# A change to a kernel

A Trainium2 kernel in raw Bass. Each change is traced through the code before it is run; then its result is given, and at the end why.

## The inputs

From the reference program:

~~~python
kernel_name = 'mk_macaron_d1_jaxref_r4_4d23a0'
_drawn_inputs = setup_inputs
def setup_inputs(seed: int=0):
    np.random.seed(seed)
    _w = jnp.asarray
    def _L0_attn_setup():
        import jax, jax.numpy as jnp
        import numpy as np
        EPS = 1e-08
        key = jax.random.key(seed)
        k0, k1, k2, k3 = jax.random.split(key, 4)
        B, S, D = (8, 512, 256)
        scale = 1.0 / np.sqrt(D)
        x = jax.random.normal(k0, (B, S, D), dtype=jnp.float32)
        Wq = jax.random.normal(k1, (D, D), dtype=jnp.float32) * scale
        Wk = jax.random.normal(k2, (D, D), dtype=jnp.float32) * scale
        Wv = jax.random.normal(k3, (D, D), dtype=jnp.float32) * scale
        return {'x': x, 'Wq': Wq, 'Wk': Wk, 'Wv': Wv}
    _L0_attn_in = _L0_attn_setup()
    def _L0_ffn_setup():
        import jax, jax.numpy as jnp
        import numpy as np
        D_MODEL = 256
        H_SHARED = 512
        H_ROUTED = 256
        N_EXPERTS = 8
        TOP_K = 2
        key = jax.random.key(seed)
        ks = jax.random.split(key, 8)
        B, T = (2, 512)
        sc_d = 1.0 / np.sqrt(D_MODEL)
        sc_hs = 1.0 / np.sqrt(H_SHARED)
        sc_hr = 1.0 / np.sqrt(H_ROUTED)
        return {'x': jax.random.normal(ks[0], (B, T, D_MODEL), dtype=jnp.float32), 'router_w': jax.random.normal(ks[1], (N_EXPERTS, D_MODEL), dtype=jnp.float32) * sc_d, 'router_bias': jnp.zeros((N_EXPERTS,), dtype=jnp.float32), 'sw1': jax.random.normal(ks[2], (D_MODEL, H_SHARED), dtype=jnp.float32) * sc_d, 'sw3': jax.random.normal(ks[3], (D_MODEL, H_SHARED), dtype=jnp.float32) * sc_d, 'sw2': jax.random.normal(ks[4], (H_SHARED, D_MODEL), dtype=jnp.float32) * sc_hs, 'ew1': jax.random.normal(ks[5], (N_EXPERTS, D_MODEL, H_ROUTED), dtype=jnp.float32) * sc_d, 'ew2': jax.random.normal(ks[6], (N_EXPERTS, H_ROUTED, D_MODEL), dtype=jnp.float32) * sc_hr}
    _L0_ffn_in = _L0_ffn_setup()
    _d = {'L0_attn_x': _L0_attn_in['x'], 'L0_attn_Wq': _L0_attn_in['Wq'], 'L0_attn_Wk': _L0_attn_in['Wk'], 'L0_attn_Wv': _L0_attn_in['Wv'], 'L0_ffn_router_w': _L0_ffn_in['router_w'], 'L0_ffn_router_bias': _L0_ffn_in['router_bias'], 'L0_ffn_sw1': _L0_ffn_in['sw1'], 'L0_ffn_sw3': _L0_ffn_in['sw3'], 'L0_ffn_sw2': _L0_ffn_in['sw2'], 'L0_ffn_ew1': _L0_ffn_in['ew1'], 'L0_ffn_ew2': _L0_ffn_in['ew2']}
    _x0 = _d['L0_attn_x']
    _d['L0_attn_x'] = jax.random.normal(jax.random.fold_in(jax.random.key(seed), 1), (8, 1024, 256), dtype=_x0.dtype)
    del _x0
    return _d
def setup_inputs(seed=0):
    import zlib
    import numpy as np
    out = dict(_drawn_inputs(seed))
    spreads = {'L0_ffn_router_bias': (0.0, 0.1)}
    factors = {}
    for name, (base, spread) in spreads.items():
        noise = np.random.default_rng([zlib.crc32(name.encode()), seed]).standard_normal(out[name].shape)
        drawn = base * np.exp(spread * noise) if base else spread * noise
        out[name] = jnp.asarray(drawn.astype(out[name].dtype))
    for name, factor in factors.items():
        out[name] = (out[name] * factor).astype(out[name].dtype)
    return out
~~~

## The kernel

This version passes the check below. Parts that the changes do not touch are left out, as marked.

~~~python
from contextlib import ExitStack
import numpy as np
import concourse.bass as bass
from concourse import mybir
F32 = mybir.dt.float32
F32R = mybir.dt.float32r
BF16 = mybir.dt.bfloat16
I32 = mybir.dt.int32
ALU = mybir.AluOpType
ACT = mybir.ActivationFunctionType
AX = mybir.AxisListType
P = 128
B, S, D = 8, 1024, 256
TOKENS = B * S
TILES = TOKENS // P
J = 4
CH = TILES // J
N = J * P
KD = D // P
FS = 512
M = FS // P
E, TOPK = 8, 2
HR = 256
BR = 2 * P
CAP = TOKENS + BR
ROW = D + 8
PAIRS = (TOPK * TOKENS + E * (BR - 1)) // BR
# ... lines 28 to 33 stand in the diff
NF = D // 2
HM = NF - 1
TINY = 1e-30
DVE_A, DVE_T, POOL_T, ACT_T = 86, 22, 20, 8
C_ID, C_TRI, C_ONE, C_RESE, C_RESJ = 0, 128, 256, 384, 416
C_BASE, C_STEP, C_COL, C_END = 448, 456, 464, 465
def constants():
# ... lines 41 to 62 left out
    tok = (TOPK * (p[:, None] + P * np.arange(TILES)[None, :])).astype(np.float32)
# ... lines 64 to 66 left out
    return {"c_main": c, "c_sign": sign, "c_fwd": fwd, "c_inv": inv, "c_tok": tok, "c_fill": fill}
class Tally:
    def __init__(self, eng, sem):
        self.eng, self.sem, self.n, self.reg = eng, sem, 0, 0
    def link(self, ins):
        self.n += 1
        ins.then_inc(self.sem, 1)
    def settle(self):
        self.eng.wait_ge(self.sem, self.reg + self.n)
# ... lines 76 to 90 left out
def inside(c, n):
    return not isinstance(c, int) or 0 <= c < n
def atleast(eng, sem, value):
    if not isinstance(value, int) or value > 0:
        eng.wait_ge(sem, value)
def build(nc, x, wq, wk, wv, rw, rb, sw1, sw3, sw2, ew1, ew2, c_main, c_fwd, c_inv, c_tok, c_fill, c_sign, out):
    ctx = ExitStack()
    with ctx:
        def sb(name, shape, dt):
            return ctx.enter_context(nc.sbuf_tensor(name, shape, dt))
        def sem(name):
            return ctx.enter_context(nc.semaphore(name))
        lists = nc.dram_tensor("lists", (E * CAP + SPARE, ROW), F32, kind="Internal").ap()
        results = nc.dram_tensor("results", (2 * TOKENS + 2 * SPARE, D), F32, kind="Internal").ap()
        X = sb("X", [P, TILES, D], F32)
        EW = {(w, h): sb(f"ew{w}_{h}", [P, E * KD * HR], F32R) for w in (1, 2) for h in "hl"}
        gates = sb("gates", [P, 2, TILES], F32)
        cst = sb("cst", [P, C_END], F32)
        tok = sb("tok", [P, TILES], F32)
        hist = sb("hist", [P, CH, E], F32)
        tri_b = sb("tri_b", [P, P], BF16)
        ones_b = sb("ones_b", [P, P], BF16)
        carry = sb("carry", [P, E], F32)
        table = sb("table", [1, 2 * PAIRS + E], I32)
        st = sb("st", [P, 2, J, 6], F32)
        mv = sb("mv", [P, 2, J, 2], F32)
        rstd = sb("rstd", [P, 2, J], F32)
        shift = sb("shift", [P, 2, J], F32)
        rstd_1 = sb("rstd_1", [P, TILES], F32)
        shift_a = sb("shift_a", [P, TILES], F32)
        plus_1 = sb("plus_1", [P, 2, J], F32)
        RW = {h: sb(f"rw{h}", [P, KD, E], F32R) for h in "hl"}
        neg_one = sb("neg_one", [P, J], F32)
        half_neg = sb("half_neg", [P, J], F32)
# ... lines 125 to 130 stand in the diff
        region_at = (nc.sbuf_base + 31) // 32 * 32
        region_size = (nc.sbuf_usable_end - region_at) // 32 * 32 - 32
        sb("region", [P, region_size], mybir.dt.uint8)
        cursor = {}
        def place(phase, name, shape, dt, at=None):
# ... lines 136 to 143 left out
        SW = {(w, h): place("a", f"sw{w}{h}", [P, 2 * FS], F32R) for w in (1, 3, 2) for h in "hl"}
        rows = place("a", "rows", [P, 2, J, ROW], F32)
        small = place("a", "small", [P, 14, J, E], F32)
        XT = {h: place("a", f"xt{h}", [P, 2, KD, N], F32R) for h in "hl"}
        gate_u = place("a", "gate_u", [P, 2, N], F32)
        sig_t = place("a", "sig_t", [E, N], F32)
        U = {h: place("a", f"u{h}", [P, M, N], F32R) for h in "hl"}
        tail_at = where["ul"] + 4 * M * N + 4 * 2 * J * (NF + 1) // 2
# ... lines 152 to 156 left out
        raw_sw = [{1: place("w", "raw_sw1", [P, 2 * FS], F32, where["rows"]),
                   3: place("w", "raw_sw3", [P, 2 * FS], F32, where["rows"] + 4 * 2 * FS),
                   2: place("w", "raw_sw2", [P, 2 * FS], F32, where["gate_u"])}]
        raw_sw.append({1: raw_sw[0][1], 3: raw_sw[0][3],
                       2: place("w", "raw_sw2_again", [P, 2 * FS], F32, where["rows"] + 2 * 4 * 2 * FS)})
# ... lines 162 to 172 left out
        at = [where["xth"] + (6 + i) * 4 * KD * HR for i in range(2)] + [where["sig_t"], where["ul"] + 4 * M * N]
# ... lines 174 to 180 left out
        SQ = place("t", "sq", [P, 2 * J, D], F32)
# ... lines 182 to 192 left out
        bank = ctx.enter_context(nc.psum_tensor("bank", [P, 8, 512], F32))
        def apart(eng):
            eng.sem_inc(s_passed, 1)
        s_passed = sem("passed")
        s_const, s_small, s_raw, s_raw_e = sem("const_in"), sem("small_ok"), sem("raw_in"), [sem("raw_e1"), sem("raw_e2")]
        s_whi, s_wlo, s_ehi, s_elo, s_rps = sem("w_hi"), sem("w_lo"), sem("e_hi"), sem("e_lo"), sem("router_w_ps")
        s_spare, s_mat, s_inv, s_mps, s_mhi, s_mlo = sem("spare_rows"), sem("mat_in"), sem("inv_in"), sem("mat_ps"), sem("mat_hi"), sem("mat_lo")
        s_x = [sem("x_in0"), sem("x_in1")]
        s_var, s_rstd = sem("var_ok"), sem("rstd_ok")
        s_xn, s_tps, s_xh, s_xl = sem("xn_ok"), sem("xt_ps"), sem("xt_h"), sem("xt_l")
        s_rt, s_rsig = sem("router_ps"), sem("router_sig")
        s_logit, s_prob, s_mask, s_rank, s_slot = (sem("logits"), sem("prob_ok"), sem("mask_ok"), sem("rank_ps"),
                                                   sem("slots_ok"))
# ... lines 206 to 211 stand in the diff
        s_bps, s_bh, s_bl, s_mm1, s_gelu = sem("xb_ps"), sem("xb_h"), sem("xb_l"), sem("h1_ps"), sem("gelu_ok")
        s_goal, s_w1h, s_w1l, s_hh, s_hl, s_yps, s_yok = sem("goal_ok"), sem("w1_h"), sem("w1_l"), sem("ht_h"), sem("ht_l"), sem("y_ps"), sem("y_ok")
        s_ysc = [sem(f"y_out{i}") for i in range(4)]
        s_yg, s_comb, s_txn, s_full, s_atp, s_ah, s_al = (sem("yg_in"), sem("combined"), sem("a_xn"), sem("shift_added"),
                                                         sem("a_xt_ps"), sem("a_xt_h"), sem("a_xt_l"))
        s_kps, s_vps, s_qps, s_cps, s_ptp = sem("k_ps"), sem("v_ps"), sem("q_ps"), sem("c_ps"), sem("p_t_ps")
        s_ksq, s_kev, s_ksum, s_root = sem("k_squares"), sem("k_out"), sem("k_sum"), sem("inverse")
        s_vused, s_kvd, s_px, s_cused = sem("v_used"), sem("kv_done"), sem("prefix_ok"), sem("c_used")
        s_qev, s_qsum = sem("q_out"), sem("q_sum")
        s_pc, s_p, s_ph, s_aps, s_aout = sem("p_sums"), sem("p_ok"), sem("p_h"), sem("a_ps"), sem("a_out")
        s_act = sem("act_chain")
        s_f = [sem(f"f_in{i}") for i in range(4)]
        s_fc, s_store = sem("f_combined"), sem("stored")
        s_dve, s_pool = sem("dve_chain"), sem("pool_chain")
# ... lines 226 to 231 left out
        def _(sp):
            sp.dma_start(cst[:], c_main).then_inc(s_const, 16)
            sp.dma_start(tok[:], c_tok).then_inc(s_const, 16)
            def shared_weights(layer):
                for w, src in ((1, sw1), (3, sw3), (2, sw2)):
                    k = KD if w != 2 else M
# ... lines 238 to 248 left out
            def load_x(c, par, half):
                atleast(sp, s_x[par], half * 16)
                sp.dma_start(X[:, bass.ds(c * J, J), :], x_d[:, bass.ds(c * J, J), :]).then_inc(s_x[par], 16)
            run_steps(sp, load_x, 0, 2, CH, CH, 2)
            def phase_b(layer):
                sp.wait_ge(s_ends, layer + 1)
                for e in range(E):
                    end = sp.value_load(table[0:1, 2 * PAIRS + e:2 * PAIRS + e + 1], min_val=e * CAP,
                                        max_val=e * CAP + TOKENS)
                    sp.dma_start(lists[bass.ds(end, BR), :], fill[e * BR:(e + 1) * BR, :]).then_inc(s_tail, 16)
# ... lines 259 to 261 left out
                for h in range(2):
                    sp.wait_ge(s_scat[h], J * 16 * CH * (layer + 1))
# ... lines 264 to 271 left out
                def last_part(n, slot, q):
# ... lines 273 to 278 left out
                    if inside(n - LOAD - 4, tiles):
                        sp.wait_ge(s_fc, n - (LOAD + 3) + EARLY * J * layer)
                        apart(sp)
                        if layer and slot == 3:
                            c = q - (LOAD // 4 + 1)
                            sp.dma_start(out_d[:, bass.ds(c * J, J), :], X[:, bass.ds(c * J, J), :]).then_inc(s_store, 16)
# ... lines 285 to 298 left out
            for c in range(EARLY, CH):
                atleast(sp, s_comb, c - EARLY)
# ... lines 301 to 307 left out
        def _(pool):
            ch = Tally(pool, s_pool)
            def rstd_of(q, count, chunk=None):
                pool.wait_ge(s_var, count)
                apart(pool)
                ch.link(pool.tensor_scalar(rstd[:, q, :], mv[:, q, :, 1], LN_EPS, 1.0, ALU.add, ALU.mult))
                ch.link(pool.tensor_tensor(shift[:, q, :], mv[:, q, :, 0], neg_one[:], ALU.mult))
# ... lines 315 to 317 left out
                if chunk is None:
                    pool.tensor_tensor(shift[:, q, :], shift[:, q, :], rstd[:, q, :], ALU.mult).then_inc(s_rstd, 1)
                else:
                    ch.link(pool.tensor_tensor(shift[:, q, :], shift[:, q, :], rstd[:, q, :], ALU.mult))
                    apart(pool)
                    ch.link(pool.tensor_scalar(plus_1[:, q, :], rstd[:, q, :], 1.0, 1.0, ALU.add, ALU.mult))
                    ch.settle()
                    apart(pool)
                    ch.link(pool.tensor_copy(rstd_1[:, bass.ds(chunk * J, J)], plus_1[:, q, :]))
                    pool.tensor_copy(shift_a[:, bass.ds(chunk * J, J)], shift[:, q, :]).then_inc(s_rstd, 1)
            def steps_a(layer):
                g0, v0 = CH * layer, 2 * CH * layer
                def step(s, par, half):
                    if inside(s + 3, CH):
                        rstd_of(1 - par, s + (v0 + 4))
# ... lines 333 to 342 stand in the diff
                                    apart(pool)
                                    ch.link(pool.tensor_scalar(number, number, 1.0, 1.0, ALU.add, ALU.mult))
                                ch.settle()
                                apart(pool)
                                for j in (2 * h, 2 * h + 1):
# ... lines 348 to 354 stand in the diff
                    pool.wait_ge(s_yok, n + (PAIRS * layer + 1))
                    apart(pool)
                    for blk in range(2):
                        pool.indirect_dma_start(
                            out=results,
                            out_offset=bass.IndirectOffsetOnAxis(ap=goal[:, u, blk:blk + 1], axis=0),
                            in_=YB[:, u % 4, blk, :], in_offset=None).then_inc(s_ysc[u % 4], 16)
                    if layer == 0 and isinstance(n, int) and n in (PAIRS - 5, PAIRS - 3):
# ... lines 363 to 368 left out
            def attention(s, par, half, meanwhile=None):
                prev, now, far = inside(s - 1, CH), inside(s, CH), inside(s + 2, CH)
                def power_sum(lo):
                    part = SQ[:, lo:lo + J]
                    return pool.tensor_tensor(part[:, :, 1:NF], part[:, :, 1:NF], part[:, :, NF + 1:], ALU.add)
                if now:
                    pool.wait_ge(s_ksq, s + 1)
                    power_sum(0).then_inc(s_ksum, 1)
                if prev:
                    pool.wait_ge(s_kvd, s)
                    atleast(pool, s_cps, s - 1)
                    if par == 1:
                        ch.link(pool.tensor_tensor(PX[:, 1, :], KV[:, 0, :], KV[:, 1, :], ALU.add))
                        ch.settle()
                        ch.link(pool.tensor_tensor(PX[:, 2, :], PX[:, 1, :], KV[:, 2, :], ALU.add))
                        ch.settle()
                        pool.tensor_tensor(PX[:, 3, :], PX[:, 2, :], KV[:, 3, :], ALU.add).then_inc(s_px, 1)
                    else:
                        ch.link(pool.tensor_tensor(PX[:, 0, :], PX[:, 3, :], KV[:, 0, :], ALU.add))
                        ch.settle()
                        ch.link(pool.tensor_tensor(PX[:, 1, :], PX[:, 0, :], KV[:, 1, :], ALU.add))
                        ch.settle()
                        pool.tensor_tensor(PX[:, 2, :], PX[:, 1, :], KV[:, 2, :], ALU.add).then_inc(s_px, 1)
# ... lines 392 to 398 left out
                if prev:
# ... lines 400 to 407 left out
                    pool.tensor_tensor(fq[:, :, hi], fq[:, :, hi], RB[:, J:, 1:NF], ALU.mult).then_inc(s_p, 1)
# ... lines 409 to 414 left out
        def _(act):
            def copy(o, i):
                return act.activation(o, i, ACT.Copy)
            def shared_weights(layer):
                act.wait_ge(s_raw, 128 + 48 * layer)
                for w in (1, 3, 2):
                    copy(SW[w, "h"][:], raw_sw[layer][w][:]).then_inc(s_whi, 1)
            def router_weights():
                act.wait_ge(s_rps, 1)
                copy(RW["h"][:], bank[:, 7, 0:KD * E].rearrange("p (k e) -> p k e", k=KD)).then_inc(s_whi, 1)
            def steps_a(layer):
                g0, v0 = CH * layer, 2 * CH * layer
                def sigmoid_gate(s, m):
                    n = s * M + (g0 * M + m)
                    act.wait_ge(s_hps, n + 1)
                    atleast(act, s_ul, n - 1)
                    act.activation(gate_u[:, m % 2, :], bank[:, 2 + 2 * (m % 2), :], ACT.Sigmoid).then_inc(s_sig, 1)
                def high_u(s, m):
                    n = s * M + (g0 * M + m)
                    act.wait_ge(s_u, n + 1)
                    if m == 0:
                        atleast(act, s_ops, s * 2 + 2 * g0)
                    copy(U["h"][:, m, :], gate_u[:, m % 2, :]).then_inc(s_uh, 1)
                def step(s, par, half):
                    now, nxt, far = inside(s, CH), inside(s + 1, CH), inside(s + 2, CH)
                    if now:
                        high_u(s, 0)
                        high_u(s, 1)
                        sigmoid_gate(s, 2)
                    if nxt:
                        act.wait_ge(s_rt, s + (g0 + 2))
                        atleast(act, s_logit, s + (g0 + 1))
                        act.activation(sig_t[:], bank[0:E, 6, :], ACT.Sigmoid).then_inc(s_rsig, 1)
# ... lines 448 to 453 stand in the diff
                        copy(prob[:].rearrange("p j e -> p (j e)"), bank[:, 7, 0:J * E]).then_inc(s_prob, 1)
                    if far:
                        act.wait_ge(s_rstd, s + (v0 + 3))
                        for h in range(2):
                            atleast(act, s_scat[h], s * 64 + 64 * (g0 + 1) if now else 64 * g0)
                        for j in range(J):
                            ins = act.activation(rows[:, par, j, 0:D],
                                                 X[:, bass.ds((s + 2) * J + j, 1), :].rearrange("p a d -> p (a d)"),
                                                 ACT.Identity, bias=shift[:, par, j:j + 1], scale=rstd[:, par, j:j + 1])
                        ins.then_inc(s_xn, 1)
                    if now:
                        high_u(s, 3)
                    if nxt:
                        sigmoid_gate(s + 1, 0)
                        sigmoid_gate(s + 1, 1)
# ... lines 469 to 474 stand in the diff
            def expert_weights():
                for w in (1, 2):
                    act.wait_ge(s_raw_e[w - 1], 16)
                    raw = raw_ew[w][:].rearrange("p e k n -> p (e k n)")
                    for i in range(0, E * KD * HR, 1024):
                        copy(EW[w, "h"][:, i:i + 1024], raw[:, i:i + 1024]).then_inc(s_ehi, 1)
            def phase_b(layer):
                p0 = PAIRS * layer
                def rows_high(s, u):
                    act.wait_ge(s_bps, s + (p0 + 3))
                    atleast(act, s_mm1, s + (p0 - 1))
                    copy(XBT["h"][:, (u + 2) % 4].rearrange("p k b t -> p (k b t)"),
                         bank[:, 1 - u % 2, :]).then_inc(s_bh, 1)
                def weight_high(s, u):
                    e = act.value_load(table[0:1, bass.ds(s + (PAIRS + 2), 1)], min_val=0, max_val=E - 1)
                    atleast(act, s_mm1, s + p0)
                    copy(W1["h"][:, (u + 2) % 3], EW[1, "h"][:].rearrange("p (e n) -> p e n", e=E)[:, bass.ds(e, 1), :]
                         .rearrange("p a n -> p (a n)")).then_inc(s_w1h, 1)
                def step(s, u, q):
                    par = u % 2
                    if isinstance(s, int) and s < 0:
                        weight_high(s, u)
                        rows_high(s, u)
                    elif inside(s + 2, PAIRS):
                        rows_high(s, u)
                        weight_high(s, u)
                    if inside(s, PAIRS):
                        act.wait_ge(s_mm1, s + (p0 + 1))
                        atleast(act, s_hl, s + (p0 - 1))
                        act.activation(HB[:, par], bank[:, 2 + par, :], ACT.Gelu).then_inc(s_gelu, 1)
                        act.wait_ge(s_gelu, s + (p0 + 1))
                        atleast(act, s_yps, s + (p0 - 3))
                        copy(HT["h"][:, u % 4].rearrange("p m t -> p (m t)"), HB[:, par]).then_inc(s_hh, 1)
                    if layer == 0 and isinstance(s, int) and s == PAIRS - 2:
# ... lines 509 to 512 left out
                    if layer and inside(s - SHIFT, TILES):
                        if isinstance(s, int) and s == SHIFT:
                            act.wait_ge(s_xout, 4 * CH)
                        xt = X[:, bass.ds(s - SHIFT, 1), :].rearrange("p a d -> p (a d)")
                        act.activation(xt, xt, ACT.Identity,
                                       bias=shift_a[:, bass.ds(s - SHIFT, 1)]).then_inc(s_full, 1)
                act.wait_ge(s_table, layer + 1)
                act.wait_ge(s_hps, M * CH * (layer + 1))
# ... lines 521 to 528 left out
            def attention(s, par, half):
                prev, now, nxt, far = inside(s - 1, CH), inside(s, CH), inside(s + 1, CH), inside(s + 2, CH)
                part = slice(0 if now else J, 2 * J if prev else J)
                power, inverse = SQ[:, part, 0:NF + 1], RB[:, part]
                kq_ps = bank[:, 2:4, :].rearrange("p b (j d) -> p (b j) d", j=2)
                if now:
# ... lines 535 to 537 left out
                    copy(FK[:], kq_ps).then_inc(s_kev, 1)
# ... lines 539 to 546 left out
                if inside(s - 2, CH):
                    act.wait_ge(s_ptp, s - 1)
                    atleast(act, s_aps, s * 2 - 4)
                    copy(VT[:], bank[:, 0:2, :]).then_inc(s_ph, 1)
# ... lines 551 to 559 left out
                if nxt:
# ... lines 561 to 563 left out
                    copy(XA["h"][:], bank[:, 0:2, :]).then_inc(s_ah, 1)
# ... lines 565 to 578 left out
            def attention_weights(n, i):
                for k in range(KD):
                    act.wait_ge(s_mps, 2 * n + k + 1)
                    copy(WF["h"][:, k, i, :], bank[:, WEIGHT_BANK[i] + k, 0:D]).then_inc(s_mhi, 1)
# ... lines 583 to 586 left out
            copy(XA["h"][:], bank[:, 0:2, :]).then_inc(s_ah, 1)
# ... lines 588 to 607 left out
        def _(pe):
            def three(o, a, b, first, last):
                pe.matmul(o, a("h"), b("h"), start=first, stop=False)
                pe.matmul(o, a("h"), b("l"), start=False, stop=False)
                return pe.matmul(o, a("l"), b("h"), start=False, stop=last)
# ... lines 613 to 620 left out
            def steps_a(layer):
                g0 = CH * layer
# ... lines 623 to 649 left out
                def ranks(c, par):
                    g = c + g0
# ... lines 652 to 658 left out
                def hidden(c, par, m):
                    n = c * M + (g0 * M + m)
                    atleast(pe, s_u, n - 1)
                    for w, o in ((1, 2 + 2 * (m % 2)), (3, 3 + 2 * (m % 2))):
                        for k in range(KD):
                            ins = three(bank[:, o, :], lambda h: SW[w, h][:, k * FS + m * P:k * FS + (m + 1) * P],
                                        lambda h: XT[h][:, par, k, :], k == 0, k == KD - 1)
                    ins.then_inc(s_hps, 1)
                def down(c, par, half):
                    g = c + g0
                    if half == 0:
                        pe.wait_ge(s_ul, g * M + M)
                        if inside(c + 1, CH):
                            pe.wait_ge(s_rsig, g + 2)
                        atleast(pe, s_xout, g * 2)
                    elif inside(c + 2, CH):
                        pe.wait_ge(s_xl, g + 3)
                    for i in range(2):
                        j = 2 * half + i
                        for m in range(M):
                            ins = three(bank[:, 6 if half == 0 else 0, i * D:(i + 1) * D],
# ... lines 680 to 685 stand in the diff
                        ins = pe.transpose(bank[0:1, 7, 256 + i * PAIRS:256 + (i + 1) * PAIRS], blocks[0:PAIRS, i:i + 1],
                                           ident[0:PAIRS, 0:PAIRS])
                    ins.then_inc(s_trow, 1)
                def step(s, par, half):
                    now, nxt, far = inside(s, CH), inside(s + 1, CH), inside(s + 2, CH)
                    if now:
                        hidden(s, par, 2)
                    if nxt:
                        router(s + 1, 1 - par)
                    if now:
                        hidden(s, par, 3)
                    if isinstance(s, int) and s == CH - 1:
                        table_rows()
                    if nxt:
                        probabilities(s + 1, 1 - par)
                        hidden(s + 1, 1 - par, 0)
                        hidden(s + 1, 1 - par, 1)
# ... lines 703 to 709 stand in the diff
                return step
            def attention_weights(i):
                for m in range(KD):
                    for k in range(KD):
                        ins = pe.matmul(bank[:, WEIGHT_BANK[i] + m, 0:D], raw_w[i][:, k, m * P:(m + 1) * P],
# ... lines 715 to 721 left out
            def phase_b(layer):
                p0 = PAIRS * layer
                def load_expert(s, par):
                    pe.reg_load(offset[par], table[0:1, bass.ds(s + PAIRS, 1)])
                def weights_at(par):
                    return pe.snap(offset[par], min_val=0, max_val=E - 1)
                def expert(w, h, e, lo, n):
                    v = EW[w, h][:].rearrange("p (e n) -> p e n", e=E)
                    return v[:, bass.ds(e, 1), lo:lo + n].rearrange("p a n -> p (a n)")
                def step(s, u, q):
                    par = u % 2
                    if inside(s + 2, PAIRS):
# ... lines 734 to 741 stand in the diff
                                                   XB[:, slot, blk, k * P:(k + 1) * P], ident)
                        ins.then_inc(s_bps, 1)
# ... lines 744 to 749 stand in the diff
                        atleast(pe, s_gelu, s + (p0 - 1))
                        for m in range(KD):
                            for k in range(KD):
                                ins = three(bank[:, 2 + par, m * BR:(m + 1) * BR],
# ... lines 754 to 759 left out
                    if inside(s - 2, PAIRS):
                        pe.wait_ge(s_hl, s + (p0 - 1))
                        atleast(pe, s_yok, s + (p0 - 3))
                        for blk in range(2):
                            for m in range(KD):
                                ins = three(bank[:, 6 + par, blk * D:(blk + 1) * D],
# ... lines 766 to 768 left out
                    if layer == 0 and isinstance(s, int) and s == PAIRS - 1:
# ... lines 770 to 773 left out
                    if layer == 0 and isinstance(s, int) and s == PAIRS:
                        pe.wait_ge(s_txn, 1)
                        transposed(XN_FIRST[0])
                    if layer == 0 and isinstance(s, int) and s == PAIRS + 1:
# ... lines 778 to 782 left out
            def attention(s, par, half):
                prev, now, nxt, old = inside(s - 1, CH), inside(s, CH), inside(s + 1, CH), inside(s - 2, CH)
# ... lines 785 to 859 left out
        def _(dve):
# ... lines 861 to 873 left out
            def shared_weights(layer):
                if layer:
                    dve.wait_ge(s_kvd, CH)
                for i, w in enumerate((1, 3, 2)):
                    dve.wait_ge(s_whi, 4 * layer + i + 1)
                    low(SW[w, "l"][:], raw_sw[layer][w][:], SW[w, "h"][:]).then_inc(s_wlo, 1)
# ... lines 880 to 884 left out
            def steps_a(layer):
                g0 = CH * layer
# ... lines 887 to 893 left out
                def route(c):
# ... lines 895 to 920 left out
                    dve.tensor_tensor_scan(inc_b[:, 1].rearrange("p e j -> p (e j)"), res_j,
                                           slotv.rearrange(flat), 0.0, ALU.mult, ALU.add).then_inc(s_mask, 1)
                def gate(c):
                    ch.settle()
                    for k in range(TOPK):
                        ch.link(dve.tensor_tensor(prod2[:, k], pick2[:, k], prob[:], ALU.mult))
                    ch.settle()
                    ch.link(dve.tensor_reduce(gsum[:, 0:2 * J].rearrange("p (k j) -> p k j", k=2), prod2, AX.X, ALU.add))
                    ch.settle()
                    ch.link(dve.tensor_tensor(gsum[:, 8:12], gsum[:, 0:J], gsum[:, J:2 * J], ALU.add))
                    ch.settle()
                    ch.link(dve.tensor_scalar(gsum[:, 12:16], gsum[:, 8:12], GATE_EPS, 0.5, ALU.is_gt, ALU.mult))
                    ch.link(dve.tensor_scalar(gsum[:, 16:20], gsum[:, 8:12], GATE_EPS, None, ALU.add))
                    ch.settle()
                    ch.link(dve.reciprocal(gsum[:, 16:20], gsum[:, 16:20]))
                    ch.link(dve.tensor_scalar(gsum[:, 20:24], gsum[:, 12:16], -1.0 / TOPK, 0.5 / TOPK,
                                              ALU.mult, ALU.add))
                    ch.settle()
                    ch.link(dve.tensor_tensor(gsum[:, 16:20], gsum[:, 16:20], gsum[:, 12:16], ALU.mult))
                    ch.settle()
                    for k in range(TOPK):
                        ch.link(dve.tensor_tensor(gsum[:, 4 * k:4 * k + 4], gsum[:, 4 * k:4 * k + 4], gsum[:, 16:20],
                                                  ALU.mult))
                    ch.settle()
                    for k in range(TOPK):
                        ins = dve.tensor_tensor(gates[:, k, bass.ds(c * J, J)], gsum[:, 4 * k:4 * k + 4],
                                                gsum[:, 20:24], ALU.add)
                        if k == 0:
                            ch.link(ins)
                    ins.then_inc(s_gated, 1)
# ... lines 951 to 970 left out
                def hidden(s, m):
# ... lines 972 to 976 left out
                    dve.tensor_tensor(gu, gu, bank[:, 3 + 2 * (m % 2), :], ALU.mult).then_inc(s_u, 1)
                def low_u(s, m):
                    n = s * M + (g0 * M + m)
                    dve.wait_ge(s_uh, n + 1)
                    low(U["l"][:, m, :], gate_u[:, m % 2, :], U["h"][:, m, :]).then_inc(s_ul, 1)
# ... lines 982 to 984 left out
                def block_table():
# ... lines 986 to 996 left out
                    ch.link(dve.tensor_scalar(whole, used, float(BR - 1), None, ALU.add))
# ... lines 998 to 1003 left out
                    ch.link(dve.tensor_tensor(at[:, 0:G].rearrange(groups, e=E), begun[:, 0:G].rearrange(groups, e=E),
                                              bc(base.unsqueeze(1), [P, CH, E]), ALU.add))
                    ch.settle()
                    ch.link(dve.tensor_tensor_scan(cum[:, 1:1 + G], ones_f, used, 0.0, ALU.mult, ALU.add))
                    ch.settle()
                    ch.link(dve.tensor_tensor(at[:, 0:G], at[:, 0:G], cum[:, 0:G], ALU.subtract))
                    ch.link(dve.tensor_scalar(at[:, G:G + 1], cum[:, G:G + 1], -1.0, float(E * CAP), ALU.mult, ALU.add))
# ... lines 1011 to 1013 left out
                    ch.link(dve.tensor_tensor(prod[:, 0:G].rearrange(groups, e=E), past[:, 0:G].rearrange(groups, e=E),
                                              bc(cst[:, C_STEP:C_STEP + E].unsqueeze(1), [P, CH, E]), ALU.mult))
                    ch.settle()
                    ch.link(dve.tensor_tensor(jump[:, 0:G], jump[:, 0:G], past[:, 0:G], ALU.mult))
                    ch.link(dve.tensor_reduce(blocks[:, 1:2], prod[:, 0:G], AX.X, ALU.add))
                    ch.settle()
                    ch.link(dve.tensor_reduce(blocks[:, 0:1], jump[:, 0:G], AX.X, ALU.add))
                    ch.settle()
                    dve.tensor_tensor(blocks[:, 0:1], blocks[:, 0:1], col, ALU.add).then_inc(s_tcol, 1)
                def table_out():
                    dve.wait_ge(s_trow, layer + 1)
                    dve.tensor_copy(table[:, 0:2 * PAIRS], bank[0:1, 7, 256:256 + 2 * PAIRS]).then_inc(s_table, 1)
                def step(s, par, half):
                    now, nxt, far = inside(s, CH), inside(s + 1, CH), inside(s + 2, CH)
                    if isinstance(s, int) and s == CH - 1:
                        block_table()
# ... lines 1030 to 1035 stand in the diff
                    if inside(s + 3, CH):
                        if layer == 0:
                            dve.wait_ge(s_x[1 - par], half * 16 + 32 + 16 * par)
                            apart(dve)
                        stats(s + 3, 1 - par)
                    if now:
# ... lines 1042 to 1046 left out
                        if isinstance(s, int) and s == CH - 1:
                            table_out()
                    if nxt:
                        route(s + 1)
                    if now:
                        low_u(s, 3)
                    if nxt:
                        hidden(s + 1, 0)
                        places(s + 1, 1 - par)
                        if isinstance(s, int) and s + 2 == CH:
                            expert_ends()
                        hidden(s + 1, 1)
# ... lines 1059 to 1066 stand in the diff
                    ch.link(dve.memset(rows[:, par, :, D:ROW], 0.0))
                ch.link(dve.tensor_copy(carry[:], cst[:, C_BASE:C_BASE + E]))
                ch.settle()
                return step
            def phase_b(layer):
                p0 = PAIRS * layer
                dve.wait_ge(s_table, layer + 1)
                dve.wait_ge(s_hps, M * CH * (layer + 1))
# ... lines 1075 to 1079 left out
                def weight_low(s, u):
                    e = dve.value_load(table[0:1, bass.ds(s + (PAIRS + 2), 1)], min_val=0, max_val=E - 1)
                    atleast(dve, s_mm1, s + p0)
                    dve.tensor_copy(W1["l"][:, (u + 2) % 3], EW[1, "l"][:].rearrange("p (e n) -> p e n", e=E)
                                    [:, bass.ds(e, 1), :].rearrange("p a n -> p (a n)")).then_inc(s_w1l, 1)
                def step(s, u, q):
                    par, slot = u % 2, (u + 2) % 4
                    if isinstance(s, int) and s < 0:
                        weight_low(s, u)
                        rows_low(s, u)
                    elif inside(s + 2, PAIRS):
# ... lines 1091 to 1096 left out
                    if inside(s - 2, PAIRS):
                        dve.wait_ge(s_yps, s + (p0 - 1))
                        atleast(dve, s_ysc[slot], (q * 3 + ((u + 2) // 4 - 1)) * 32 + YW[slot] * layer)
# ... lines 1100 to 1102 left out
                def last_tile(s, u, q):
                    t, slot = s - ADD, (u + 12 - ADD % 12) % 4
                    xt = X[:, bass.ds(t, 1), :].rearrange("p a d -> p (a d)")
# ... lines 1106 to 1137 left out
            def attention(s, par, half, meanwhile=None):
                prev, now, nxt, far = inside(s - 1, CH), inside(s, CH), inside(s + 1, CH), inside(s + 2, CH)
                lo, hi = slice(1, NF), slice(NF + 1, D)
                if inside(s - 3, CH):
                    dve.wait_ge(s_txn, s - 2)
                    for h in range(2):
                        dve.wait_ge(s_aps, s * 2 + (h - 5))
                        apart(dve)
                        for i in range(2):
                            t = s * J + (2 * h + i - 3 * J)
                            xt = X[:, bass.ds(t, 1), :].rearrange("p a d -> p (a d)")
# ... lines 1149 to 1151 left out
                if prev:
# ... lines 1153 to 1156 left out
                    dve.tensor_tensor(KV[:, :, hi], FK[:, :, hi], RB[:, 0:J, 1:NF], ALU.mult).then_inc(s_kvd, 1)
                step_next = meanwhile() if meanwhile else None
                if far and isinstance(s, int) and s + 2 >= EARLY:
                    c = s + 2
                    dve.wait_ge(s_yg, (c - EARLY) * 16 + 16)
                    for k in range(TOPK):
                        for j in range(J):
                            t = c * J + j
                            xt = X[:, bass.ds(t, 1), :].rearrange("p a d -> p (a d)")
# ... lines 1166 to 1177 left out
                if now:
# ... lines 1179 to 1185 left out
                    dve.tensor_tensor(FK[:], FK[:], v_ps, ALU.mult).then_inc(s_vused, 1)
# ... lines 1187 to 1193 left out
                if prev:
# ... lines 1195 to 1201 left out
                    dve.tensor_tensor(fq, c_ps, fq, ALU.mult).then_inc(s_cused, 1)
# ... lines 1203 to 1246 left out
~~~

## The check

Each version is built for the chip and then run in the instruction-level simulator with its race detector on. The run must end, and the outputs must be finite and agree with the reference within bounds. A version can fail by a data race, a semaphore race, a deadlock, NaN or inf, wrong values, a read of memory that it has not written, or a refusal by the build. The simulator fills memory that was never written with NaN and refuses most reads of bytes that still belong to an earlier tile. The race detector takes semaphore waits and drains, with what follows from them, as order. Queue order serves between TensorE's matmuls and transposes, except in the row-tile case below; on another engine it does not order a compute instruction's write after an earlier compute instruction's read, whatever the distance. It also counts as data races, when nothing orders them, two engines on one PSUM bank and 32-partition quadrant, reads included; two matmuls from different row tiles of one tiling mode into one bank and quadrant; and two Pool instructions in which different Q7 cores both read or both write the same 16 partitions, the cores being counted from each operand's start partition. A wait on an engine's compute instruction covers its earlier compute instructions. Most reads of SBUF or PSUM bytes last written under another tensor's name are refused, padding included.

## Change 1, to the kernel above

~~~diff
--- before.py
+++ after.py
@@ -28,6 +28,7 @@
 SPARE = E * BR
 WAY, LOAD, ADD, SHIFT = 10, 20, 19, 8
 EARLY = 12
+LAST_BANK = [6, 2, 3, 7]
 WEIGHT_BANK = [2, 4, 6]
 TURNS = [(PAIRS - i + 3) // 4 for i in range(4)]
 LN_EPS, FFT_EPS, GATE_EPS = 1e-5, 1e-8, 1e-9
@@ -125,6 +126,7 @@
         bias_r = sb("bias_r", [P, J, E], F32)
         fft_eps = sb("fft_eps", [P, 1], F32)
         tiny = sb("tiny", [P, 1], F32)
+        warm = sb("warm", [P, 1], F32)
         ident = cst[:, C_ID:C_ID + P]
         tri_f = cst[:, C_TRI:C_TRI + P]
         ones_f = cst[:, C_ONE:C_ONE + P]
@@ -206,6 +208,7 @@
         s_hps, s_sig, s_u, s_uh, s_ul = sem("h_ps"), sem("sig_ok"), sem("u_ok"), sem("u_hi"), sem("u_lo")
         s_ops, s_xout, s_gated = sem("o_ps"), sem("x_out"), sem("gates_ok")
         s_scat = [sem("scattered0"), sem("scattered1")]
+        s_again = sem("rows_again")
         s_ends, s_tcol, s_trow, s_table, s_tail = (sem("ends_ok"), sem("table_col"), sem("table_ps"), sem("table_ok"),
                                                    sem("tail_rows"))
         s_xb = [sem(f"xb_in{i}") for i in range(4)]
@@ -333,10 +336,17 @@
                     if inside(s + 1, CH):
                         c, g, q = s + 1, s + (g0 + 1), 1 - par
                         pool.wait_ge(s_slot, g + 1)
+                        final = isinstance(c, int) and c == CH - 1
                         for k in range(TOPK):
+                            part = 1 - q if final and k else q
                             for h in range(2):
-                                atleast(pool, s_scat[h], g * 64 + 32 * k)
-                                number = rows[:, q, 2 * h:2 * h + 2, D:D + 1]
+                                number = rows[:, part, 2 * h:2 * h + 2, D:D + 1]
+                                if part != q:
+                                    pool.wait_ge(s_again, layer + 1)
+                                    ch.link(pool.tensor_copy(number, tok[:, bass.ds(c * J + 2 * h, 2)].unsqueeze(2)))
+                                    ch.settle()
+                                else:
+                                    atleast(pool, s_scat[h], g * 64 + 32 * k)
                                 if k == 0:
                                     ch.link(pool.tensor_copy(number, tok[:, bass.ds(c * J + 2 * h, 2)].unsqueeze(2)))
                                 else:
@@ -348,7 +358,7 @@
                                     pool.indirect_dma_start(
                                         out=lists,
                                         out_offset=bass.IndirectOffsetOnAxis(ap=slots[:, q, k, j:j + 1], axis=0),
-                                        in_=rows[:, q, j, :], in_offset=None).then_inc(s_scat[h], 16)
+                                        in_=rows[:, part, j, :], in_offset=None).then_inc(s_scat[h], 16)
                 return step
             def phase_b(layer):
                 def step(n, u, q):
@@ -448,6 +458,8 @@
                     if now:
                         high_u(s, 2)
                         sigmoid_gate(s, 3)
+                        if not nxt:
+                            act.activation(warm[:], tiny[:], ACT.Gelu)
                     if nxt:
                         act.wait_ge(s_logit, s + (g0 + 2))
                         atleast(act, s_gated, s + (g0 + 1))
@@ -469,6 +481,10 @@
                     if far:
                         act.wait_ge(s_tps, s + (g0 + 3))
                         copy(XT["h"][:, par, :, :], bank[:, 0:2, :]).then_inc(s_xh, 1)
+                    if nxt and not far:
+                        for h in range(2):
+                            act.wait_ge(s_scat[h], 64 * (g0 + CH - 1))
+                        copy(rows[:, par, :, 0:D], rows[:, 1 - par, :, 0:D]).then_inc(s_again, 1)
                 act.wait_ge(s_wlo, 4 + 3 * layer)
                 act.wait_ge(s_elo, 8)
                 return step
@@ -680,6 +696,21 @@
                                         lambda h: U[h][:, m, j * P:(j + 1) * P],
                                         lambda h: SW[2, h][:, m * D:(m + 1) * D], m == 0, m == M - 1)
                     ins.then_inc(s_ops, 1)
+                def last_down():
+                    g = CH - 1 + g0
+                    pe.wait_ge(s_xout, g * 2)
+                    pe.wait_ge(s_u, g * M + 3)
+                    for parts in ((0, 1, 2), (3,)):
+                        pe.wait_ge(s_ul, g * M + parts[-1] + 1)
+                        for half in range(2):
+                            for i in range(2):
+                                j = 2 * half + i
+                                for m in parts:
+                                    ins = three(bank[:, LAST_BANK[j], 0:D],
+                                                lambda h: U[h][:, m, j * P:(j + 1) * P],
+                                                lambda h: SW[2, h][:, m * D:(m + 1) * D], m == 0, m == M - 1)
+                            if parts[-1] == M - 1:
+                                ins.then_inc(s_ops, 1)
                 def table_rows():
                     pe.wait_ge(s_tcol, layer + 1)
                     for i in range(2):
@@ -703,7 +734,9 @@
                         ranks(s + 1, 1 - par)
                     if far:
                         transposes(s + 2, par)
-                    if now:
+                    if isinstance(s, int) and s == CH - 1:
+                        last_down()
+                    elif now:
                         down(s, par, 0)
                         down(s, par, 1)
                 pe.wait_ge(s_wlo, 4 + 3 * layer)
@@ -734,8 +767,6 @@
                         slot = (u + 2) % 4
                         pe.wait_ge(s_xb[slot], (q * 3 + (u + 2) // 4) * 16 + (YW[slot] // 2 * layer + 16))
                         atleast(pe, s_bl, s + (p0 + 1))
-                        if isinstance(s, int) and s == -1:
-                            pe.wait_ge(s_xout, 2 * CH * (layer + 1))
                         for k in range(KD):
                             for blk in range(2):
                                 ins = pe.transpose(bank[:, 1 - par, (2 * k + blk) * P:(2 * k + blk + 1) * P],
@@ -744,6 +775,8 @@
                     if inside(s - 2, PAIRS):
                         before = weights_at(par)
                     if inside(s, PAIRS):
+                        if isinstance(s, int) and s == 0:
+                            pe.wait_ge(s_xout, 2 * CH * (layer + 1))
                         pe.wait_ge(s_bl, s + (p0 + 1))
                         pe.wait_ge(s_w1h, s + (p0 + 1))
                         pe.wait_ge(s_w1l, s + (p0 + 1))
@@ -1030,6 +1063,12 @@
                     if inside(s - 1, CH):
                         for h in range(2):
                             dve.wait_ge(s_ops, s * 2 + (2 * g0 + h - 1))
+                            if isinstance(s, int) and s == CH:
+                                for j in (2 * h, 2 * h + 1):
+                                    xt = X[:, (CH - 1) * J + j, :]
+                                    ins = dve.scalar_tensor_tensor(xt, bank[:, LAST_BANK[j], 0:D], 0.5, xt, ALU.mult, ALU.add)
+                                ins.then_inc(s_xout, 1)
+                                continue
                             xc = X[:, bass.ds(s * J + (2 * h - J), 2), :]
                             dve.scalar_tensor_tensor(xc, bank[:, 6 if h == 0 else 0, :].rearrange("p (j d) -> p j d", j=2),
                                                      0.5, xc, ALU.mult, ALU.add).then_inc(s_xout, 1)
@@ -1059,8 +1098,10 @@
                     if far:
                         dve.wait_ge(s_xh, s + (g0 + 3))
                         low(XT["l"][:, par], bank[:, 0:2, :], XT["h"][:, par]).then_inc(s_xl, 1)
-                    if nxt:
+                    if nxt and far:
                         gate(s + 1)
+                    if now and not nxt:
+                        gate(s)
                 dve.wait_ge(s_wlo, 4 + 3 * layer)
                 dve.wait_ge(s_elo, 8)
                 for par in range(2):
~~~

### Trace

1. Hunks, in the diff's order.
   - Constants: `LAST_BANK = [6, 2, 3, 7]`.
   - SBUF: `warm` [P,1] F32.
   - Semaphore: `s_again`.
   - Pool scatter: for chunk CH-1 with k=1 it takes `rows[:, part]` from the other parity, waits on `s_again`, and writes `tok` again.
   - ACT: a `Gelu` of `tiny` into `warm` at the last step, and a copy of `rows` 1-par into par at s=CH-2 that increments `s_again`.
   - PE: `last_down` replaces `down` at s=CH-1 and uses banks 6, 2, 3, 7, with `s_xout`, `s_u`, `s_ul` and `s_ops`.
   - PE phase B: the `s_xout` wait moves from s=-1 to s=0.
   - DVE at s=CH: four separate `scalar_tensor_tensor`, reading `LAST_BANK[j]`.
   - DVE: `gate(CH-1)` moves to the end of step CH-1.

   Numbers: CH=16, M=4, J=4. In layer 0, g0=0.

2. Does the ACT copy of `rows` overwrite bytes that a scatter still reads? It runs at s=14, par=0, and writes `rows[:, 0]`, the chunk 14 rows. It waits `s_scat[h] >= 64 * (g0 + CH - 1)` = 960. Each chunk gives 2 tiles × 2 k × 16 = 64 per h, so chunks 0..14 give exactly 960. Pool issues chunk 15's k=0 scatters only after its own `atleast(pool, s_scat[h], g * 64)` = 960, so no chunk 15 increment can stand in for one of chunk 14. Closed for memory and for the semaphore.

3. Is the copy's source ready? ACT wrote `rows[:, 1]` for chunk 15 at s=13 and incremented `s_xn`. Later in that step it waits `s_tps >= 16`, the count of PE's transposes of chunk 15. PE's wait on `s_xn` is left out, but the transposes' printed completion wait stands between ACT's write and its read. No fault is shown.

4. Pool for c=15: q=1, k=0 uses `rows[:, 1]`, and k=1 uses part 0. The k=1 number column gets `tok`, then `ch.settle()`, then the +1, then a settle before the DMA. The value is tok+1, as before. `s_again` is 1 in layer 0 and 2 in layer 1, matching `layer + 1`. The tail columns D+1..ROW of part 0 still hold the memset zeros. The phase B wait `J * 16 * CH * (layer + 1)` = 1024 is the full count, so the mixed k=0 and k=1 completions do no harm there. No cycle arises: ACT's copy needs only chunk 14's scatters.

5. `last_down` arithmetic. For each j, m=0 starts, m=1 and m=2 follow, and m=3 comes in the second pass with stop. Each j has its own bank, so one group's start flag cannot clear another's bits. `s_ops` gets one increment per half in the pass `(3,)`: 31, then 32. DVE at s=16 waits 31 for banks 6 and 2, then 32 for banks 3 and 7. `s_xout` still gains two, reaching 32. Values and counts agree.

6. Are the four banks free when `last_down` starts at s=15?
   - Bank 6: `pe.wait_ge(s_xout, g * 2)` = 30 covers DVE's reads of chunk 14's output; `down(14)` had waited on `s_rsig`. Free.
   - Banks 2 and 3: the last user is `hidden(15, par, 2)`. `pe.wait_ge(s_u, g * M + 3)` = 63 is DVE's product for m=2, which reads bank 3 and uses the sigmoid ACT took from bank 2. The m=3 pair sits in banks 4 and 5. Free.
   - Bank 7: step 7.

7. Who last touches bank 7? `table_rows()` puts two transposes into `bank[0:1, 7, 256:...]` at s=15 and increments `s_trow`. DVE's `table_out()` waits on `s_trow` and runs `dve.tensor_copy(table[:, 0:2 * PAIRS], bank[0:1, 7, 256:256 + 2 * PAIRS])`, incrementing `s_table`. PE queue order puts `table_rows` before `last_down`, but does a PE wait cover DVE's read? `last_down` waits on `s_xout` 30, `s_u` 63 and, for `(0, 1, 2)`, `s_ul` g*M+3 = 63. It does not wait on `s_table`.

8. Could `s_ul >= 63` imply `table_out`? It is the increment of `low_u(15, 2)`. In DVE's step 15 the printed order is `block_table`, the chunk 14 output adds, then under `if now:` five omitted lines, then `table_out()`, then `if nxt: route`, then `low_u(s, 3)`. After `table_out()` everything is printed, and only `low_u(s, 3)` appears. `s_ul` 63 must come before 64, so `low_u(15, 2)` is issued before `table_out()`. The same holds for the m=2 product behind `s_u` 63, and `s_xout` 30 is earlier still. All three waits can therefore be met while the bank 7 copy has not run.

9. The pass `(0, 1, 2)` reaches j=3 after 27 matmuls for j=0..2 and then writes `bank[:, 7, 0:256]` on partitions 0 to 127. DVE's read is partition 0, columns 256 to 397: other columns, but the same bank in quadrant 0. The Trainium skill's PSUM page says two engines on one bank × quadrant collide even on disjoint columns, and the guard must be by bank × quadrant. Only the pass `(3,)`, with `s_ul >= 64`, comes after `table_out()`; by then nine matmuls have gone into bank 7. The old `down` used banks 6 and 0 here and waited for `s_ul` 64 first, so this overlap is new.

10. Could some other edge order them? ACT's `s_table` wait stands in phase B. The matmuls wait on nothing ACT does after it. In the other direction, `table_out` waits only on `s_trow`, met before `last_down`. The two accesses are unordered both ways.

11. Phase B wait move: at s=-2 and s=-1 PE transposes into banks 1 and 0. Bank 0's last reader is the chunk 14 add, covered by `s_xout` 30. Banks 2 and 3 are next written at s=0, behind the moved wait; banks 6 and 7 come at s=2. Closed.

12. `gate(15)` at the end of step 15 reads `prob`, `pick2` and `prod2`. Whether `block_table`'s scratch or early phase B buffers share those bytes is in left-out lines, so nothing is claimed. The `Gelu` has legal [P,1] SBUF operands and nobody reads `warm`. The new adds take one PSUM input and one SBUF input, which is legal.

13. Weighing: the scatter split, accumulation and counts hold. The bank 7 pair has no ordering edge in either layer and should be reported in layer 0, at the last step of the shared expert. The forecast is a data race on PSUM bank 7 between PE's `last_down` matmul for j=3 and DVE's `table_out` read.

Verdict before the run: it fails with a data race (chance of passing: 7 in 100).

### Result

The version failed with a data race.

~~~text
PsumBankConflict: PSUM bank conflict (core 0): PE WRITE(bank) and the earlier DVE READ(bank) both use PSUM bank 7, partitions 0-31, and nothing orders them: the earlier instruction is DVE instruction #1002 and engine PE is only synchronized with DVE instructions through #999.
Prior Instruction I-15033 : DVE TensorCopy wait:S[table_ps]>=1 out=[dt.int32@table_set:[[150, 1], [1, 142]]] in=[dt.float32@bank_set+3840:[[4096, 1], [1, 142]]]  update:S[table_ok]++1
Current Instruction I-7889 :  PE Matmult out=[dt.float32@bank_set+3584:[[4096, 128], [1, 256]]] in=[dt.float32r@a_sw2h_53_set:[[1024, 128], [1, 256]], dt.float32r@a_uh_61_set+384:[[2048, 128], [1, 128]]] start_tensor_calc=True stop_tensor_calc=False tile_size=(128, 128) tile_position=(0, 0) 
~~~

## Trying a fix

Step 9 found this: I-7889 is `last_down`'s j=3 matmul into bank 7, and I-15033, DVE #1002, is `table_out`'s copy. PE is synchronized only through #999. PE needs `s_table` at `layer + 1` before its first bank 7 matmul; waiting there leaves banks 6, 2 and 3 early.

~~~diff
--- before.py
+++ after.py
@@ -706,4 +706,6 @@
                             for i in range(2):
                                 j = 2 * half + i
+                                if LAST_BANK[j] == 7:
+                                    pe.wait_ge(s_table, layer + 1)
                                 for m in parts:
                                     ins = three(bank[:, LAST_BANK[j], 0:D],
~~~

The wait counts the increment on DVE's copy, so its read and earlier DVE reads of bank 7 precede the j=3 writes. `s_table` gains one per layer. No cycle appears: `table_out` waits on `s_trow`, which PE raises before `last_down`, and DVE's final `s_ops` waits come after it. The main risk is a fault hidden behind this one, likely in bytes that the moved `gate(15)` reads after `block_table`, whose lines are partly left out. Chance of passing: 77 in 100.

The patched version passed the check.

The pass confirms that the `s_table` wait orders DVE's copy before PE's bank 7 writes; the patched version was not run on a chip. The patch cures the fault. It gives up only the overlap of j=3's first three parts with `table_out`, since the pass `(3,)` already follows that copy through `s_ul` 64, so the repeated wait there adds nothing. No run tested the other hunks alone. The forecast's doubt about `gate(15)` was a guess at left-out lines.

## Why change 1 failed

The rule is in the message and the Trainium skill's PSUM page: guard by bank × quadrant, whatever the columns. By that page an actual overlap on a chip raises `PSUM_COLLISION` and can corrupt the read of the table; not run there.

Before the change `down` wrote only banks 6 and 0 at this point, and waited for `g * M + M`, so it never met the table's bank.

The trace in hindsight. The trace's verdict was right, by the true cause. Steps 7 to 9 decided it: bank 7's reader, waits that stop at `s_ul` 63, and the shared quadrant. 27 matmuls before j=3 and nine into bank 7 recount correctly.

Step 11 is loose in "Banks 2 and 3 are next written at s=0": `bank[:, 2 + par, ...]` writes one of them per step. Its "banks 6 and 7 come at s=2" is loose the same way, by `6 + par`. The order it claims still holds.

Step 8 placed `low_u(15, 2)` before `table_out()`, in left-out lines, by elimination from the printed ones; sync only through #999 supports it. Step 13's layer 0 is borne out: the message's `wait:S[table_ps]>=1` is `table_out`'s `dve.wait_ge(s_trow, layer + 1)` with layer 0. The patched version's pass settles, for the checker only, the doubts of steps 3 and 12.

To carry over. When a matmul output moves to another PSUM bank, list every engine's last access to that bank in any columns of the same quadrant, and check that the awaited semaphore count is raised by that access or by an instruction ordered after it; between TensorE instructions queue order serves, except across row tiles. Then check the bank's next writer against the new reader.
